# A change to a kernel

A Trainium2 kernel in Tile. Each change is traced through the code before it is run; then its result is given, and at the end why.

## The inputs

From the reference program:

~~~python
kernel_name = 'mk_adaln_attn_ffn_d1_seqx_r8_38d985'
~~~

The reference program's inputs, by name, type and shape:

~~~text
x: float32 [128, 32, 512]
itok_B_0_15: int32 [128]
itok_B_3_7: int32 [128]
L0_cond_weights: float32 [16, 32, 32]
L0_attn_w_qkv: float32 [1536, 512]
L0_attn_q_ln_w: float32 [512]
L0_attn_q_ln_b: float32 [512]
L0_attn_k_ln_w: float32 [512]
L0_attn_k_ln_b: float32 [512]
L0_attn_w_out: float32 [512, 512]
L0_cond2_weight: float32 [8, 512, 512]
L0_ffn_gate_w: float32 [512, 8]
L0_ffn_up_w: float32 [512, 1024]
L0_ffn_down_w: float32 [1024, 512]
L0_ffn_fc1_w: float32 [512, 256]
L0_ffn_fc2_w: float32 [256, 512]
L0_ffn_expert_w: float32 [256, 256]
L0_ffn_ln_gamma: float32 [512]
L0_ffn_ln_beta: float32 [512]
~~~

## The kernel

This version passes the check below.

~~~python
from contextlib import ExitStack
import numpy as np
import concourse.bass as bass
import concourse.tile as tile
from concourse import mybir
from concourse.bass import ds, ts
from concourse.masks import make_identity
from concourse._compat import with_exitstack
F32 = mybir.dt.float32
I32 = mybir.dt.int32
AF = mybir.ActivationFunctionType
ALU = mybir.AluOpType
AX = mybir.AxisListType
P = 128
B, S, D = 128, 32, 512
H, HD = 32, 16
NT = B * S
NTILE = NT // P
SEQ = P // S
DC = D // P
HC = H // DC
HQ = HC // 2
INT = 1024
FC = INT // P
LAT = 256
LC = LAT // P
NE = 8
NA = 8
NCOND = 16
GRP = 2
ROUT = (0, NE + D // 2, NE + D)
CLIP = 8.0
EPS = 1e-5
NEG = -1.0e30
@with_exitstack
def adaln_attn_ffn(
    ctx: ExitStack,
    tc: tile.TileContext,
    x: bass.AP,
    cond: bass.AP,
    adapter: bass.AP,
    cond_w: bass.AP,
    w_qkvT: bass.AP,
    ln_cols: bass.AP,
    w_outT: bass.AP,
    adapt_w: bass.AP,
    gate_w: bass.AP,
    up_w: bass.AP,
    down_w: bass.AP,
    fc1T: bass.AP,
    fc2_w: bass.AP,
    expertT: bass.AP,
    gamma: bass.AP,
    beta: bass.AP,
    attn_bias: bass.AP,
    masks: bass.AP,
    out: bass.AP,
):
    nc = tc.nc
    const = ctx.enter_context(tc.tile_pool(name="const", bufs=1))
    ps = ctx.enter_context(tc.tile_pool(name="ps", bufs=8, space=bass.MemoryType.PSUM))
    def bank(name):
        return ps.tile([P, 512], F32, tag="ps", name=name)
    ident = const.tile([P, P], F32, name="ident")
    make_identity(nc, ident)
    eps = const.tile([P, 1], F32, name="eps")
    nc.gpsimd.memset(eps, EPS)
    cond_b = const.tile([P, NTILE], I32, name="cond_b")
    nc.sync.dma_start(
        out=cond_b, in_=cond.unsqueeze(1).broadcast_to([SEQ, S, NTILE])
    )
    msk = const.tile([P, SEQ + HC], F32, name="msk")
    nc.scalar.dma_start(out=msk, in_=masks)
    chan = const.tile([P, NTILE], I32, name="chan")
    for j in range(SEQ):
        nc.gpsimd.iota(
            chan[j * S : (j + 1) * S, :], pattern=[[0, NTILE]], base=0, channel_multiplier=1
        )
    rows = const.tile([P, NTILE], I32, name="rows")
    nc.vector.scalar_tensor_tensor(
        out=rows, in0=cond_b, scalar=float(S), in1=chan, op0=ALU.mult, op1=ALU.add
    )
    m_seq = msk[:, 0:SEQ]
    m_half = const.tile([P, HQ], F32, name="m_half")
    nc.vector.tensor_tensor(
        out=m_half, in0=msk[:, SEQ : SEQ + HQ], in1=msk[:, SEQ + HQ : SEQ + HC], op=ALU.add
    )
    ids = const.tile([1, B], I32, name="ids")
    wqkv_sb = const.tile([P, DC, 3 * D], F32, name="wqkv_sb")
    lnc = const.tile([P, 4, DC], F32, name="lnc")
    qaff = const.tile([P, 2, DC], F32, name="qaff")
    bias_sb = const.tile([P, H * S], F32, name="bias_sb")
    wout_sb = const.tile([P, DC, D], F32, name="wout_sb")
    rout_sb = const.tile([P, DC, ROUT[2]], F32, name="rout_sb")
    up_sb = const.tile([P, DC, INT], F32, name="up_sb")
    down_sb = const.tile([P, FC, D], F32, name="down_sb")
    gam_sb = const.tile([P, D], F32, name="gam_sb")
    bet_sb = const.tile([P, D], F32, name="bet_sb")
    xp = ctx.enter_context(tc.tile_pool(name="xp", bufs=6))
    wp = ctx.enter_context(tc.tile_pool(name="wp", bufs=8))
    w1 = ctx.enter_context(tc.tile_pool(name="w1", bufs=1))
    w2 = ctx.enter_context(tc.tile_pool(name="w2", bufs=2))
    hp = ctx.enter_context(tc.tile_pool(name="hp", bufs=FC + 2))
    sm = ctx.enter_context(tc.tile_pool(name="sm", bufs=4))
    dram = ctx.enter_context(tc.tile_pool(name="dram", bufs=2, space=bass.MemoryType.DRAM))
    tiles = {}
    pairs = {}
    exp_t = wp.tile([P, LC, LAT], F32, tag="adw", name="exp_t")
    nc.scalar.dma_start(out=exp_t, in_=expertT.rearrange("(c p) f -> p c f", p=P))
    fc2_t = wp.tile([P, LC, D], F32, tag="adw", name="fc2_t")
    nc.scalar.dma_start(out=fc2_t, in_=fc2_w.rearrange("(c p) f -> p c f", p=P))
    fc1_t = w2.tile([P, LC, D], F32, tag="hT2", name="fc1_t")
    e2 = w2.tile([P, LC, D], F32, tag="hT2", name="e2")
    def routed_inner(l):
        pe2 = bank(f"pe2_{l}")
        for m in range(LC):
            nc.tensor.matmul(
                pe2, lhsT=exp_t[:, m, ts(l, P)], rhs=fc2_t[:, m, :],
                start=(m == 0), stop=(m == LC - 1),
            )
        nc.scalar.copy(e2[:, l, :], pe2)
    def routed_outer(c):
        pro = bank(f"pro_{c}")
        for l in range(LC):
            for g in range(DC):
                nc.tensor.matmul(
                    pro[ts(g, S), :],
                    lhsT=fc1_t[:, l, g * P + c * S : g * P + (c + 1) * S], rhs=e2[:, l, :],
                    start=(l == 0), stop=(l == LC - 1),
                )
        nc.scalar.copy(rout_sb[:, c, NE:], pro)
    def rstd_of(mv, n, name):
        std = sm.tile([P, n], F32, tag=f"std{n}", name=f"std_{name}")
        nc.scalar.activation(std, mv[:, :, 1], AF.Sqrt, bias=eps)
        r = sm.tile([P, n], F32, tag=f"rstd{n}", name=f"rstd_{name}")
        nc.vector.reciprocal(r, std)
        return r
    def load(t):
        x_t = xp.tile([P, D], F32, tag="x", name=f"x_{t}")
        nc.sync.dma_start(out=x_t, in_=x[ts(t, P), :])
        cw = sm.tile([P, S], F32, tag="cw", name=f"cw_{t}")
        nc.gpsimd.indirect_dma_start(
            out=cw,
            out_offset=None,
            in_=cond_w,
            in_offset=bass.IndirectOffsetOnAxis(ap=rows[:, t : t + 1], axis=0),
        )
        tiles[t] = {"x": x_t, "cw": cw}
    last_adapter_dma = []
    def load_adapters(t):
        loads, regs = nc.values_load_multi_w_load_instructions(
            ids[0:1, ts(t, SEQ)], engines=[mybir.EngineType.SP], min_val=0, max_val=NA - 1
        )
        for ins in loads if last_adapter_dma else ():
            tc.add_manual_dep(
                ins.ins, last_adapter_dma[-1].ins.name,
                mybir.DependencyInfo(
                    mybir.DependencyClass.NoSync, mybir.DependencyReason.DATA
                ),
                reason="registers",
            )
        halves = []
        for half in range(2):
            row = []
            for j in range(SEQ):
                w = wp.tile([P, 2, D], F32, tag="adw", name=f"adw_{t}_{half}_{j}")
                dma = nc.sync.dma_start(
                    out=w.rearrange("p c o -> p (c o)"),
                    in_=adapt_w[ds(regs[j], 1), half, :, :].rearrange("a p f -> (a p) f"),
                )
                last_adapter_dma[:] = [dma]
                row.append(w)
            halves.append(row)
        tiles[t]["adw"] = halves
    def mix(t):
        s = tiles[t]
        blk = w2.tile([P, SEQ, S], F32, tag="blk", name=f"blk_{t}")
        nc.gpsimd.tensor_tensor(
            out=blk,
            in0=s["cw"].unsqueeze(1).broadcast_to([P, SEQ, S]),
            in1=m_seq.unsqueeze(2).broadcast_to([P, SEQ, S]),
            op=ALU.mult,
        )
        pxc = bank(f"pxc_{t}")
        for c in range(DC):
            nc.tensor.matmul(
                pxc[:, ts(c, P)], lhsT=s["x"][:, ts(c, P)],
                rhs=blk.rearrange("p a b -> p (a b)"), start=True, stop=True,
            )
        s["xcT"] = w1.tile([P, DC, P], F32, tag="xcT", name=f"xcT_{t}")
        nc.scalar.copy(s["xcT"].rearrange("p c n -> p (c n)"), pxc)
    def project(t, i, chunks=range(DC)):
        s = tiles[t]
        if chunks[0] == 0:
            if i == 0:
                s["qk"] = w2.tile([P, 2, D], F32, tag="qk", name=f"qk_{t}")
                s["v"] = w2.tile([P, D], F32, tag="v", name=f"v_{t}")
                s["mv"] = sm.tile([P, 2, 2], F32, tag="mv2", name=f"mv_{t}")
            s["pp", i] = bank(f"pqkv_{t}_{i}")
        for c in chunks:
            nc.tensor.matmul(
                s["pp", i], lhsT=s["xcT"][:, c, :], rhs=wqkv_sb[:, c, ts(i, D)],
                start=(c == 0), stop=(c == DC - 1),
            )
        if chunks[-1] < DC - 1:
            return
        nc.vector.tensor_scalar(
            out=s["qk"][:, i, :] if i < 2 else s["v"], in0=s["pp", i],
            scalar1=-CLIP, scalar2=CLIP, op0=ALU.max, op1=ALU.min,
        )
        if i < 2:
            st = sm.tile([P, 6], F32, tag="st", name=f"st_{t}_{i}")
            nc.vector.bn_stats(out=st, in_=s["qk"][:, i, :])
            nc.vector.bn_aggr(out=s["mv"][:, i, :], in_=st)
    def normalise(t):
        s = tiles[t]
        r = rstd_of(s["mv"], 2, f"qk_{t}")
        for i in range(2):
            nc.vector.tensor_scalar(
                out=s["qk"][:, i, :], in0=s["qk"][:, i, :],
                scalar1=s["mv"][:, i, 0:1], scalar2=r[:, i : i + 1],
                op0=ALU.subtract, op1=ALU.mult,
            )
    last_flip = []
    def after(ins, first):
        tc.add_manual_dep(
            ins.ins, first.ins.name,
            mybir.DependencyInfo(mybir.DependencyClass.NoSync, mybir.DependencyReason.DATA),
            reason="order",
        )
    def swap(srcs, name):
        n = len(srcs)
        blocks = w1.tile([P, DC, n, DC, S], F32, tag=f"blocks{n}", name=f"blocks_{name}")
        out = (w1 if n == 1 else w2).tile([P, SEQ, n, DC, S], F32, tag=f"T{n}", name=f"T_{name}")
        for k, src in enumerate(srcs):
            last_flip[:] = [nc.vector.transpose(
                out=blocks[:, :, k], in_=src.rearrange("p (c i d) -> p i c d", c=DC, i=DC)
            )]
        away = dram.tile([SEQ, S, DC, n * P], F32, tag=f"away{n}", name=f"away_{name}")
        nc.sync.dma_start(
            out=away.rearrange("j d i n -> (j d) (i n)"),
            in_=blocks.rearrange("p i k c n -> p (i k c n)"),
        )
        for i in range(DC):
            nc.sync.dma_start(
                out=out[ts(i, S)].rearrange("p j k c n -> p j (k c n)"),
                in_=away[:, :, i].rearrange("j d n -> d j n"),
            )
        return out
    def flat(src, name):
        pt = bank(f"pt_{name}")
        for c in range(DC):
            nc.tensor.transpose(pt[:, ts(c, P)], src[:, ts(c, P)], ident)
        return pt.rearrange("p (c j n) -> p j c n", c=DC, j=SEQ)
    def turn(t):
        s = tiles[t]
        if t < 2 * GRP:
            s["T"] = w2.tile([P, SEQ, 2, DC, S], F32, tag="T2", name=f"T_qk_{t}")
            s["raw"] = [flat(s["qk"][:, i, :], f"{t}_{i}") for i in range(2)]
        else:
            s["T"] = swap([s["qk"][:, i, :] for i in range(2)], f"qk_{t}")
            s["raw"] = [s["T"][:, :, i] for i in range(2)]
    def scale(t):
        s = tiles[t]
        q, k = s["T"][:, :, 0], s["T"][:, :, 1]
        s["kx"] = w1.tile([P, DC, SEQ, HQ, S], F32, tag="kx", name=f"kx_{t}")
        for c in range(DC):
            nc.scalar.activation(
                k[:, :, c], s["raw"][1][:, :, c], AF.Identity,
                bias=lnc[:, 3, c : c + 1], scale=lnc[:, 2, c : c + 1],
            )
            kx = nc.vector.tensor_tensor(
                out=s["kx"][:, c],
                in0=k[:, :, c].unsqueeze(2).broadcast_to([P, SEQ, HQ, S]),
                in1=m_half.unsqueeze(1).unsqueeze(3).broadcast_to([P, SEQ, HQ, S]),
                op=ALU.mult,
            )
            if c == 0 and last_flip:
                after(kx, last_flip[-1])
        for c in range(DC):
            nc.scalar.activation(
                q[:, :, c], s["raw"][0][:, :, c], AF.Identity,
                bias=qaff[:, 1, c : c + 1], scale=qaff[:, 0, c : c + 1],
            )
    def scores(t):
        s = tiles[t]
        s["s"] = w1.tile([P, H, S], F32, tag="s", name=f"s_{t}")
        banks = [bank(f"psc_{t}_{r}") for r in range(2)]
        for c in range(DC):
            for b in range(SEQ):
                for r in range(2):
                    rows_r = slice(r * P // 2, (r + 1) * P // 2)
                    nc.tensor.matmul(
                        banks[r][ts(b, S), ts(c, HQ * S)],
                        lhsT=s["T"][rows_r, b, 0, c],
                        rhs=s["kx"][rows_r, c, b].rearrange("p h k -> p (h k)"),
                        start=True, stop=True,
                    )
        for r in range(2):
            nc.vector.tensor_tensor(
                out=s["s"].rearrange("p (c r h) k -> p r c (h k)", c=DC, r=2)[:, r],
                in0=banks[r].rearrange("p (c n) -> p c n", c=DC),
                in1=bias_sb.rearrange("p (c r n) -> p r c n", c=DC, r=2)[:, r],
                op=ALU.add,
            )
    def exponent(t):
        s = tiles[t]
        mx = sm.tile([P, H], F32, tag="mx", name=f"mx_{t}")
        nc.vector.tensor_reduce(out=mx, in_=s["s"], axis=AX.X, op=ALU.max)
        nc.gpsimd.tensor_tensor(
            out=s["s"], in0=s["s"], in1=mx.unsqueeze(2).broadcast_to([P, H, S]),
            op=ALU.subtract,
        )
        s_flat = s["s"].rearrange("p h k -> p (h k)")
        nc.scalar.activation(s_flat, s_flat, AF.Exp)
    def share(t):
        s = tiles[t]
        den = sm.tile([P, H], F32, tag="den", name=f"den_{t}")
        nc.vector.tensor_reduce(out=den, in_=s["s"], axis=AX.X, op=ALU.add)
        rden = sm.tile([P, H], F32, tag="rden", name=f"rden_{t}")
        nc.vector.reciprocal(rden, den)
        nc.gpsimd.tensor_tensor(
            out=s["s"], in0=s["s"], in1=rden.unsqueeze(2).broadcast_to([P, H, S]), op=ALU.mult
        )
    def flip(t):
        s = tiles[t]
        s["pT"] = w1.tile([P, H, S], F32, tag="pT", name=f"pT_{t}")
        nc.vector.transpose(
            out=s["pT"].rearrange("p h q -> p (h q)"),
            in_=s["s"].rearrange("p h k -> p (h k)"),
        )
    def spread(t):
        s = tiles[t]
        s["vx"] = []
        for half in range(2):
            vx = w2.tile([P, H // 2, SEQ, HD], F32, tag="vx", name=f"vx_{t}_{half}")
            nc.gpsimd.tensor_tensor(
                out=vx,
                in0=s["v"][:, ts(half, D // 2)].rearrange("p (h d) -> p h d", d=HD).unsqueeze(2)
                .broadcast_to([P, H // 2, SEQ, HD]),
                in1=m_seq.unsqueeze(1).unsqueeze(3).broadcast_to([P, H // 2, SEQ, HD]),
                op=ALU.mult,
            )
            s["vx"].append(vx)
    def weigh(t):
        s = tiles[t]
        po = bank(f"po_{t}")
        for h in range(H):
            nc.tensor.matmul(
                po[ts(h % 4, S), :].rearrange(
                    "p (e b i d) -> p e i b d", e=DC, b=SEQ, d=HD
                )[:, h // 8, h // 4 % 2],
                lhsT=s["pT"][:, h, :],
                rhs=s["vx"][h // (H // 2)][:, h % (H // 2)],
                start=True, stop=True,
            )
        s["aT"] = w1.tile([P, DC, SEQ, S], F32, tag="aT", name=f"aT_{t}")
        nc.vector.transpose(
            out=s["aT"].rearrange("p e b q -> p (e b q)"), in_=po
        )
    def attend(t):
        s = tiles[t]
        pw = bank(f"pw_{t}")
        for g in range(4):
            nc.tensor.matmul(
                pw, lhsT=s["aT"][:, g].rearrange("p b q -> p (b q)"), rhs=wout_sb[:, g, :],
                start=(g == 0), stop=(g == 3),
            )
        nc.vector.tensor_tensor(out=s["x"], in0=s["x"], in1=pw, op=ALU.add)
    def turn_x(t):
        s = tiles[t]
        if t <= GRP:
            s["xT"] = w1.tile([P, SEQ, 1, DC, S], F32, tag="T1", name=f"T_x_{t}")[:, :, 0]
            nc.scalar.copy(s["xT"], flat(s["x"], f"{t}_x"))
        else:
            s["xT"] = swap([s["x"]], f"x_{t}")[:, :, 0]
        nc.gpsimd.tensor_tensor(out=s["x"], in0=s["x"], in1=bet_sb, op=ALU.add)
    def adapt(t):
        s = tiles[t]
        if t % GRP == 0:
            pairs[t // GRP] = {
                "hT": w2.tile([P, DC, GRP * P], F32, tag="hT2", name=f"hT2_{t}"),
                "acts": [],
            }
        pad = bank(f"pad_{t}")
        for j in range(SEQ):
            for c in range(DC):
                for g in range(DC):
                    nc.tensor.matmul(
                        pad[ts(g, S), ts(j, P)], lhsT=s["xT"][:, j, c],
                        rhs=s["adw"][c // 2][j][:, c % 2, ts(g, P)],
                        start=(c == 0), stop=(c == DC - 1),
                    )
        nc.vector.transpose(
            out=pairs[t // GRP]["hT"][:, :, ts(t % GRP, P)].rearrange(
                "p e (j n) -> p e j n", j=SEQ
            ),
            in_=pad.rearrange("p (j e d) -> p e j d", j=SEQ, d=S),
        )
    def route(t, half):
        s = tiles[t]
        hT = pairs[t // GRP]["hT"]
        n = ROUT[half + 1] - ROUT[half]
        pr = bank(f"pr_{t}_{half}")
        for c in range(DC):
            nc.tensor.matmul(
                pr[:, :n], lhsT=hT[:, c, ts(t % GRP, P)],
                rhs=rout_sb[:, c, ROUT[half] : ROUT[half + 1]],
                start=(c == 0), stop=(c == DC - 1),
            )
        if half == 0:
            top = sm.tile([P, 8], F32, tag="top", name=f"top_{t}")
            nc.vector.max(out=top, in_=pr[:, :NE])
            s["gs"] = sm.tile([P, 1], F32, tag="gs", name=f"gs_{t}")
            nc.vector.tensor_tensor(out=s["gs"], in0=top[:, 0:1], in1=top[:, 1:2], op=ALU.add)
            s["y"] = w2.tile([P, D], F32, tag="y", name=f"y_{t}")
            nc.scalar.activation(s["y"][:, : n - NE], pr[:, NE:n], AF.Copy, scale=s["gs"])
        else:
            nc.scalar.activation(s["y"][:, D - n :], pr[:, :n], AF.Copy, scale=s["gs"])
    def up(g, f):
        pair = pairs[g]
        pu = bank(f"pu_{g}_{f}")
        for c in range(DC):
            nc.tensor.matmul(
                pu[:, : GRP * P], lhsT=up_sb[:, c, ts(f, P)], rhs=pair["hT"][:, c, :],
                start=(c == 0), stop=(c == DC - 1),
            )
        a = hp.tile([P, GRP * P], F32, tag="act", name=f"act_{g}_{f}")
        nc.scalar.activation(a, pu[:, : GRP * P], AF.Relu)
        nc.gpsimd.tensor_tensor(out=a, in0=a, in1=a, op=ALU.mult)
        pair["acts"].append(a)
    def down(t, quarter):
        s = tiles[t]
        if quarter == 0:
            s["pd"] = bank(f"pd_{t}")
        for f in range(2 * quarter, 2 * quarter + 2):
            nc.tensor.matmul(
                s["pd"], lhsT=pairs[t // GRP]["acts"][f][:, ts(t % GRP, P)],
                rhs=down_sb[:, f, :], start=(f == 0), stop=(f == FC - 1),
            )
    def total(t):
        s = tiles[t]
        y = s["y"]
        nc.vector.tensor_tensor(out=y, in0=y, in1=s["pd"], op=ALU.add)
        st = sm.tile([P, 6], F32, tag="st", name=f"stf_{t}")
        nc.vector.bn_stats(out=st, in_=y)
        mv = s["mvf"] = sm.tile([P, 1, 2], F32, tag="mv1", name=f"mvf_{t}")
        nc.vector.bn_aggr(out=mv[:, 0, :], in_=st)
    def finish(t):
        s = tiles.pop(t)
        y, mv = s["y"], s["mvf"]
        r = rstd_of(mv, 1, f"f_{t}")
        nc.vector.scalar_tensor_tensor(
            out=y, in0=y, scalar=mv[:, 0, 0:1], in1=gam_sb, op0=ALU.subtract, op1=ALU.mult
        )
        nc.vector.scalar_tensor_tensor(
            out=y, in0=y, scalar=r, in1=s["x"], op0=ALU.mult, op1=ALU.add
        )
        eng = nc.sync if t >= NTILE - GRP else nc.gpsimd
        eng.dma_start(out=out[ts(t, P), :], in_=y)
    load(0)
    for cols in ((0, 1), (2,)):
        for c in range(DC):
            for i in cols:
                nc.sync.dma_start(
                    out=wqkv_sb[:, c, ts(i, D)], in_=w_qkvT[c * P : (c + 1) * P, ts(i, D)]
                )
    load(1)
    for l in range(LC):
        routed_inner(l)
    mix(0)
    for c in range(DC):
        for i in range(2):
            project(0, i, (c,))
    normalise(0)
    project(0, 2)
    nc.sync.dma_start(out=lnc, in_=ln_cols)
    nc.vector.tensor_scalar_mul(qaff, lnc[:, 0:2, :], float(HD) ** -0.5)
    nc.sync.dma_start(out=fc1_t, in_=fc1T.rearrange("(c p) f -> p c f", p=P))
    nc.sync.dma_start(out=bias_sb, in_=attn_bias)
    nc.sync.dma_start(out=ids, in_=adapter)
    load(2)
    for i in range(DC):
        nc.sync.dma_start(
            out=wout_sb[ts(i, S), :, :], in_=w_outT[:, i, :].rearrange("(e r) o -> r e o", r=S)
        )
    load_adapters(0)
    load(3)
    nc.sync.dma_start(out=bet_sb, in_=beta.broadcast_to([P, D]))
    for g in range(DC):
        nc.sync.dma_start(
            out=rout_sb[ts(g, S), :, :NE], in_=gate_w[:, g, :].rearrange("(e d) n -> d e n", d=S)
        )
    for g in range(DC):
        nc.sync.dma_start(
            out=up_sb[ts(g, S), :, :],
            in_=up_w[g * P : (g + 1) * P, :].rearrange("(e d) f -> d e f", d=S),
        )
    mix(1)
    project(1, 0)
    turn(0)
    scale(0)
    spread(0)
    project(1, 1)
    routed_outer(0)
    routed_outer(1)
    scores(0)
    exponent(0)
    normalise(1)
    routed_outer(2)
    routed_outer(3)
    turn(1)
    project(1, 2)
    share(0)
    mix(2)
    project(2, 0)
    scale(1)
    flip(0)
    project(2, 1)
    weigh(0)
    spread(1)
    scores(1)
    attend(0)
    exponent(1)
    normalise(2)
    project(2, 2)
    turn_x(0)
    turn(2)
    mix(3)
    project(3, 0)
    share(1)
    adapt(0)
    load_adapters(1)
    nc.sync.dma_start(out=down_sb, in_=down_w.rearrange("(c p) f -> p c f", p=P))
    nc.sync.dma_start(out=gam_sb, in_=gamma.broadcast_to([P, D]))
    flip(1)
    project(3, 1)
    weigh(1)
    spread(2)
    scale(2)
    route(0, 0)
    attend(1)
    normalise(3)
    route(0, 1)
    turn_x(1)
    turn(3)
    adapt(1)
    def when(ok, step, *args):
        if ok:
            step(*args)
    for t in range(GRP, NTILE + GRP):
        here, ahead = t < NTILE, t + 1 < NTILE
        g = t // GRP - 1
        def fill(i):
            if t % GRP == 0:
                up(g, i)
            else:
                down(g * GRP + i // 4, i % 4)
        when(t + 2 < NTILE, load, t + 2)
        when(here, load_adapters, t)
        more = ahead and t > GRP
        when(more, mix, t + 1)
        when(here, scores, t)
        when(here, exponent, t)
        when(t > GRP and t % GRP == 0, finish, t - GRP - 1)
        when(more, project, t + 1, 0)
        when(here, share, t)
        when(more, project, t + 1, 1)
        when(here, flip, t)
        when(more, normalise, t + 1)
        when(more, turn, t + 1)
        fill(0)
        fill(1)
        when(t > GRP, route, t - GRP, 0)
        fill(2)
        if not more:
            fill(3)
        if t == GRP:
            fill(4)
            project(t + 1, 2)
        when(here, weigh, t)
        if t == GRP:
            fill(5)
        when(t > GRP, route, t - GRP, 1)
        when(here, attend, t)
        if t == GRP:
            fill(6)
        when(here, turn_x, t)
        if more:
            project(t + 1, 2)
            fill(3)
        when(t % GRP, total, g * GRP)
        when(t % GRP, finish, g * GRP)
        when(ahead, spread, t + 1)
        if t > GRP:
            fill(4)
        when(ahead, scale, t + 1)
        if t > GRP:
            fill(5)
            fill(6)
        fill(7)
        when(t % GRP, total, g * GRP + 1)
        when(here, adapt, t)
    finish(NTILE - 1)
def _attn_bias():
    m = np.arange(1, H + 1, dtype=np.float32) * np.float32(8.0 / H)
    slopes = np.float32(1.0) / np.power(np.float32(2.0), m)
    pos = np.arange(S)
    rel = pos[None, :] - pos[:, None]
    one = np.where(
        rel[:, None, :] <= 0,
        slopes[None, :, None] * rel[:, None, :].astype(np.float32),
        np.float32(NEG),
    ).astype(np.float32)
    return np.tile(one.reshape(S, H * S), (SEQ, 1))
def _masks():
    p = np.arange(P)
    seq = (p[:, None] // S == np.arange(SEQ)[None, :]).astype(np.float32)
    head = (p[:, None] // HD == np.arange(HC)[None, :]).astype(np.float32)
    return np.concatenate([seq, head], axis=1)
def kernel(
    x, itok_B_0_15, itok_B_3_7, L0_cond_weights, L0_attn_w_qkv, L0_attn_q_ln_w, L0_attn_q_ln_b,
    L0_attn_k_ln_w, L0_attn_k_ln_b, L0_attn_w_out, L0_cond2_weight, L0_ffn_gate_w, L0_ffn_up_w,
    L0_ffn_down_w, L0_ffn_fc1_w, L0_ffn_fc2_w, L0_ffn_expert_w, L0_ffn_ln_gamma, L0_ffn_ln_beta,
):
    import concourse.bacc as bacc
    from concourse.bass_utils import run_bass_kernel_spmd
    cols = np.stack(
        [np.asarray(a).reshape(DC, P).T
         for a in (L0_attn_q_ln_w, L0_attn_q_ln_b, L0_attn_k_ln_w, L0_attn_k_ln_b)],
        axis=1,
    )
    ad = np.asarray(L0_cond2_weight).transpose(0, 2, 1).reshape(NA, 2, 2, P, D)
    ad = ad.transpose(0, 1, 3, 2, 4).reshape(NA, 2, P, 2 * D)
    wo = np.asarray(L0_attn_w_out).T.reshape(H // 4, 4, HD, D)
    wo = wo.transpose(0, 2, 1, 3).reshape(P, 4, D)
    ins = {
        "x": np.asarray(x).reshape(NT, D),
        "cond": np.asarray(itok_B_0_15).reshape(NTILE, SEQ).T,
        "adapter": np.asarray(itok_B_3_7).reshape(1, B),
        "cond_w": np.asarray(L0_cond_weights).reshape(NCOND * S, S),
        "w_qkvT": np.asarray(L0_attn_w_qkv).T,
        "ln_cols": cols,
        "w_outT": wo,
        "adapt_w": ad,
        "gate_w": np.asarray(L0_ffn_gate_w).reshape(DC, P, NE).transpose(1, 0, 2),
        "up_w": np.asarray(L0_ffn_up_w),
        "down_w": np.asarray(L0_ffn_down_w),
        "fc1T": np.asarray(L0_ffn_fc1_w).T,
        "fc2_w": np.asarray(L0_ffn_fc2_w),
        "expertT": np.asarray(L0_ffn_expert_w).T,
        "gamma": np.asarray(L0_ffn_ln_gamma).reshape(1, D),
        "beta": np.asarray(L0_ffn_ln_beta).reshape(1, D),
        "attn_bias": _attn_bias(),
        "masks": _masks(),
    }
    nc = bacc.Bacc("TRN2", target_bir_lowering=False, num_devices=1)
    arrays, args = {}, []
    for name, a in ins.items():
        a = np.ascontiguousarray(a)
        arrays[f"in_{name}"] = a
        args.append(
            nc.dram_tensor(f"in_{name}", a.shape, mybir.dt.from_np(a.dtype), kind="ExternalInput").ap()
        )
    out = nc.dram_tensor("out", (NT, D), F32, kind="ExternalOutput").ap()
    with tile.TileContext(nc) as tc:
        adaln_attn_ffn(tc, *args, out)
    r = run_bass_kernel_spmd(nc, [arrays], core_ids=[0])
    return r.results[0]["out"].reshape(B, S, D)
~~~

## The check

Each version is built for the chip and then run in the instruction-level simulator with its race detector on. The run must end, and the outputs must be finite and agree with the reference within bounds. A version can fail by a data race, a semaphore race, a deadlock, NaN or inf, wrong values, a read of memory that it has not written, or a refusal by the build. The simulator fills memory that was never written with NaN and refuses most reads of bytes that still belong to an earlier tile. Tile gives a tile its slot at its first write; tiles of one tag take their slots in the order in which the code first writes them, while other ready work may be reordered; a deadlock over slots is found when the kernel is built. The race detector takes semaphore waits and drains, with what follows from them, as order. Queue order serves between TensorE's matmuls and transposes, except in the row-tile case below; on another engine it does not order a compute instruction's write after an earlier compute instruction's read, whatever the distance. It also counts as data races, when nothing orders them, two engines on one PSUM bank and 32-partition quadrant, reads included; two matmuls from different row tiles of one tiling mode into one bank and quadrant; and two Pool instructions in which different Q7 cores both read or both write the same 16 partitions, the cores being counted from each operand's start partition. A wait on an engine's compute instruction covers its earlier compute instructions. Most reads of SBUF or PSUM bytes last written under another tensor's name are refused, padding included.

## Change 1, to the kernel above

~~~diff
--- before.py
+++ after.py
@@ -96,7 +96,7 @@
     down_sb = const.tile([P, FC, D], F32, name="down_sb")
     gam_sb = const.tile([P, D], F32, name="gam_sb")
     bet_sb = const.tile([P, D], F32, name="bet_sb")
-    xp = ctx.enter_context(tc.tile_pool(name="xp", bufs=6))
+    xp = ctx.enter_context(tc.tile_pool(name="xp", bufs=7))
     wp = ctx.enter_context(tc.tile_pool(name="wp", bufs=8))
     w1 = ctx.enter_context(tc.tile_pool(name="w1", bufs=1))
     w2 = ctx.enter_context(tc.tile_pool(name="w2", bufs=2))
@@ -231,7 +231,7 @@
     def swap(srcs, name):
         n = len(srcs)
         blocks = w1.tile([P, DC, n, DC, S], F32, tag=f"blocks{n}", name=f"blocks_{name}")
-        out = (w1 if n == 1 else w2).tile([P, SEQ, n, DC, S], F32, tag=f"T{n}", name=f"T_{name}")
+        out = w1.tile([P, SEQ, n, DC, S], F32, tag=f"T{n}", name=f"T_{name}")
         for k, src in enumerate(srcs):
             last_flip[:] = [nc.vector.transpose(
                 out=blocks[:, :, k], in_=src.rearrange("p (c i d) -> p i c d", c=DC, i=DC)
@@ -255,7 +255,7 @@
     def turn(t):
         s = tiles[t]
         if t < 2 * GRP:
-            s["T"] = w2.tile([P, SEQ, 2, DC, S], F32, tag="T2", name=f"T_qk_{t}")
+            s["T"] = w1.tile([P, SEQ, 2, DC, S], F32, tag="T2", name=f"T_qk_{t}")
             s["raw"] = [flat(s["qk"][:, i, :], f"{t}_{i}") for i in range(2)]
         else:
             s["T"] = swap([s["qk"][:, i, :] for i in range(2)], f"qk_{t}")
@@ -369,7 +369,7 @@
         nc.vector.tensor_tensor(out=s["x"], in0=s["x"], in1=pw, op=ALU.add)
     def turn_x(t):
         s = tiles[t]
-        if t <= GRP:
+        if t < GRP:
             s["xT"] = w1.tile([P, SEQ, 1, DC, S], F32, tag="T1", name=f"T_x_{t}")[:, :, 0]
             nc.scalar.copy(s["xT"], flat(s["x"], f"{t}_x"))
         else:
@@ -486,6 +486,7 @@
         )
     load_adapters(0)
     load(3)
+    load(4)
     nc.sync.dma_start(out=bet_sb, in_=beta.broadcast_to([P, D]))
     for g in range(DC):
         nc.sync.dma_start(
@@ -529,78 +530,67 @@
     mix(3)
     project(3, 0)
     share(1)
+    scale(2)
     adapt(0)
     load_adapters(1)
     nc.sync.dma_start(out=down_sb, in_=down_w.rearrange("(c p) f -> p c f", p=P))
     nc.sync.dma_start(out=gam_sb, in_=gamma.broadcast_to([P, D]))
     flip(1)
+    scores(2)
+    exponent(2)
     project(3, 1)
     weigh(1)
     spread(2)
-    scale(2)
     route(0, 0)
+    normalise(3)
     attend(1)
-    normalise(3)
+    share(2)
+    turn(3)
+    scale(3)
+    turn_x(1)
+    flip(2)
     route(0, 1)
-    turn_x(1)
-    turn(3)
-    adapt(1)
     def when(ok, step, *args):
         if ok:
             step(*args)
     for t in range(GRP, NTILE + GRP):
-        here, ahead = t < NTILE, t + 1 < NTILE
+        here, ahead, two = t < NTILE, t + 1 < NTILE, t + 2 < NTILE
         g = t // GRP - 1
         def fill(i):
             if t % GRP == 0:
                 up(g, i)
             else:
                 down(g * GRP + i // 4, i % 4)
-        when(t + 2 < NTILE, load, t + 2)
+        when(t + 3 < NTILE, load, t + 3)
+        when(t <= NTILE, adapt, t - 1)
+        when(ahead, scores, t + 1)
+        when(here, weigh, t)
         when(here, load_adapters, t)
-        more = ahead and t > GRP
-        when(more, mix, t + 1)
-        when(here, scores, t)
-        when(here, exponent, t)
+        when(ahead, exponent, t + 1)
         when(t > GRP and t % GRP == 0, finish, t - GRP - 1)
-        when(more, project, t + 1, 0)
-        when(here, share, t)
-        when(more, project, t + 1, 1)
-        when(here, flip, t)
-        when(more, normalise, t + 1)
-        when(more, turn, t + 1)
+        when(t > GRP, route, t - GRP, 0)
+        when(two, mix, t + 2)
         fill(0)
+        when(two, project, t + 2, 0)
+        when(ahead, share, t + 1)
+        when(two, project, t + 2, 1)
+        when(ahead, flip, t + 1)
+        when(two, normalise, t + 2)
+        when(two, turn, t + 2)
+        when(here, attend, t)
+        when(here, turn_x, t)
         fill(1)
-        when(t > GRP, route, t - GRP, 0)
         fill(2)
-        if not more:
-            fill(3)
-        if t == GRP:
-            fill(4)
-            project(t + 1, 2)
-        when(here, weigh, t)
-        if t == GRP:
-            fill(5)
+        fill(3)
+        when(t % GRP, total, g * GRP)
+        when(ahead, project, t + 1, 2)
+        when(ahead, spread, t + 1)
+        when(t % GRP, finish, g * GRP)
+        when(two, scale, t + 2)
         when(t > GRP, route, t - GRP, 1)
-        when(here, attend, t)
-        if t == GRP:
-            fill(6)
-        when(here, turn_x, t)
-        if more:
-            project(t + 1, 2)
-            fill(3)
-        when(t % GRP, total, g * GRP)
-        when(t % GRP, finish, g * GRP)
-        when(ahead, spread, t + 1)
-        if t > GRP:
-            fill(4)
-        when(ahead, scale, t + 1)
-        if t > GRP:
-            fill(5)
-            fill(6)
-        fill(7)
+        for i in range(4, 8):
+            fill(i)
         when(t % GRP, total, g * GRP + 1)
-        when(here, adapt, t)
     finish(NTILE - 1)
 def _attn_bias():
     m = np.arange(1, H + 1, dtype=np.float32) * np.float32(8.0 / H)
~~~

### Trace

1. The diff in order.
 - `xp` goes from 6 to 7 slots of tag "x" (2 KiB each).
 - Tag "T2" moves from `w2` (2 slots) to `w1` (1 slot), in `swap` and in `turn`.
 - `turn_x` uses PE transposes for t < 2, where it was t <= 2.
 - `load(4)` is added to the prologue.
 - Prologue: `scale(2)`, `scores(2)`, `exponent(2)`, `share(2)`, `flip(2)` and `scale(3)` are pulled in, and `adapt(1)` moves to the loop.
 - Loop: the pipeline runs one tile deeper, with `load` t+3, `adapt` t-1, `scores`/`exponent`/`share`/`flip` t+1, `mix`/`project` 0 and 1/`normalise`/`turn`/`scale` t+2. `project(t + 1, 2)` and `spread(t + 1)` stay at t+1.
 The tags "xcT", "kx", "s", "pT", "vx", "v", "qk", "y", "hT2", "adw", "cw" and the eight PSUM slots of "ps" keep their counts.

2. Space. Tag "x" adds 2048 bytes per partition. One T2 tile is 4·2·4·32·4 = 4096 bytes, and one slot fewer removes 4096. The net is 2048 bytes less, so space does not get tighter.

3. "x" slots. `load(t+3)` at trip t=2 makes x_5, so tiles 0..5 are live: six. At t=3, x_6 makes seven. `finish(0)` comes in trip 3 through `when(t % GRP, finish, g * GRP)`, so at t=4 tiles 1..7 are live: seven. `finish(1)` comes in trip 4, and at t=5 tiles 2..8 are live. Seven slots suffice. "cw": cw_4 needs cw_0, last read by `mix(0)`, which stands well before `load(4)`. This closes.

4. "T2" with one slot. T_qk_t is first written in `scale(t)` for t < 4, by the activation into `k[:, :, c]`, and in `swap` afterwards. It is last read in `scores(t)`. Code order: scale 0, scores 0, scale 1, scores 1, scale 2, scores 2, scale 3, then in trip 2 `scores(3)` before `turn(4)`, and in trip 3 `scores(4)` before `turn(5)`. Each tile is read out before the next is written. "kx" follows the same sequence through `scale` and `scores`.

5. "s" and "pT". s_t lives from `scores(t)` to `flip(t)`. Prologue: `flip(1)`, `scores(2)`, `flip(2)`; trip 2: `scores(3)`, `flip(3)`. pT: `flip(2)` in the prologue, `weigh(2)` in trip 2 before `flip(3)`. Both stay within one slot.

6. "T1", "adw", "vx". xT: `adapt(0)` precedes `turn_x(1)`; `adapt(1)` in trip 2 precedes `turn_x(2)`. adw: `load_adapters(2)` follows `adapt(1)`, and the eight slots hold one tile's eight halves. vx: `weigh(2)` precedes `spread(3)`. These close too. `hT2`: `adapt(1)` stands before the first `up(0, 0)`, so both halves of the pair are written before they are read.

7. "xcT" is next: `s["xcT"] = w1.tile([P, DC, P], F32, tag="xcT", ...)`, and `w1` has `bufs=1`. It is written by `nc.scalar.copy(...)` in `mix(t)`, and read by `project(t, 0)`, `project(t, 1)` and `project(t, 2)`. Prologue: mix 1, project (1,0), (1,1), (1,2); mix 2, project (2,0), (2,1), (2,2); mix 3, project (3,0), (3,1). No `project(3, 2)` appears in the prologue; the prologue ends with xcT_3 live.

8. Trip t=2 for "xcT": `two` is 4 < 32, so `when(two, mix, t + 2)` runs `mix(4)`, then `project(4, 0)` and `project(4, 1)`. Only further down does `when(ahead, project, t + 1, 2)` run `project(3, 2)`, whose matmuls read `s["xcT"]` of tile 3. The question is whether xcT_4 can get its slot while xcT_3 has that reader outstanding. The one slot belongs to xcT_3 until all its accessors are done, the four matmuls of `project(3, 2)` among them. So the copy in `mix(4)` waits for `project(3, 2)`.

9. Could the scheduler put `project(3, 2)` ahead, since its operands `wqkv_sb` and xcT_3 are ready? Its output is `bank("pqkv_3_2")`, tag "ps", first written by its first matmul. Tiles of one tag are first written in code order. The "ps" tile pqkv_4_0 is first written by `project(4, 0)`, earlier in the code. So the first write of pqkv_3_2 must follow that of pqkv_4_0.
 pqkv_4_0's first matmul has `lhsT=s["xcT"][:, 0, :]` of tile 4, so it needs the copy in `mix(4)`.
 The ring is: copy of `mix(4)` waits for the xcT slot; the slot waits for `project(3, 2)`; that waits for its place in tag "ps" behind `project(4, 0)`; that waits for the copy of `mix(4)`. The number of free banks does not matter, because the order alone closes the ring.

10. Does the old order have the same shape? In the old loop, trip 2 has `more` false, so no `mix`, and it runs `project(3, 2)`. Trip 3 runs `mix(4)`, project (4,0), (4,1) and (4,2) in one trip. xcT_t is therefore always fully read before xcT_{t+1} is written. The change splits the three projections across two trips with the next `mix` between them. Trip 3 repeats it: `mix(5)` stands before `project(4, 2)`. The last trip with `two`, t=29, has `mix(31)` before `project(30, 2)`.

11. Remaining places, briefly. `v`: v_3 is first written in trip 2 and v_4 in trip 3, with `spread` after each, within two slots. "y": `finish(0)` in trip 3 and `finish(1)` in trip 4 before `route(2, 0)`; y_0 and y_1 fill two slots. `turn_x(2)` now takes `swap`, whose n=1 tile was already in `w1` under "T1". None of these adds a fault.

12. Weighing. The single xcT slot is asked for by tile 4 while tile 3 still has a reader that comes later in code order, and that reader's PSUM tile is queued behind one depending on xcT_4. The cycle holds on every schedule and appears while slots are assigned, before anything runs. Space and the other tags closed. The forecast is a deadlock over slots found at the build.

Verdict before the run: it deadlocks (chance of passing: 3 in 100).

### Result

The version deadlocked.

~~~text
DeadlockException: Deadlock detected!
Tile xcT_4_1138 (needed by I-1139, InstTensorCopy from kernel.py::191) is waiting for a slot of tag 'xcT' of pool 'w1' (bufs=1); all of that tag's slots are held by xcT_3_617.
Tile blk_7_2227 (needed by I-2228, InstTensorTensor from kernel.py::178) is waiting for a slot of tag 'blk' of pool 'w2' (bufs=2); all of that tag's slots are held by blk_5_1500, blk_6_1852.
Tile cw_11_3089 (needed by I-3092, InstDMACopy from kernel.py::142) is waiting for a slot of tag 'cw' of pool 'sm' (bufs=4); all of that tag's slots are held by cw_10_2743, cw_7_1635, cw_8_2016, cw_9_2362.
Tile adw_3_0_0_1469 (needed by I-1470, InstDMACopy from kernel.py::167) is waiting for a slot of tag 'adw' of pool 'wp' (bufs=8); all of that tag's slots are held by adw_2_0_0_1111, adw_2_0_1_1113, adw_2_0_2_1115, adw_2_0_3_1117, adw_2_1_0_1119, adw_2_1_1_1121, adw_2_1_2_1123, adw_2_1_3_1125.
Tile x_7_1633 (needed by I-1634, InstDMACopy from kernel.py::140) is waiting for a slot of tag 'x' of pool 'xp' (bufs=7); all of that tag's slots are held by x_0_118, x_1_136, x_2_197, x_3_260, x_4_266, x_5_930, x_6_1287.
If the tiles on a line above must be live at the same time, raise bufs= for their tag or give some of them another tag.
  line 656, in kernel: with tile.TileContext(nc) as tc:
~~~

## Trying a fix

Steps 8 and 9 found it: xcT_4, asked for by the copy in `mix(4)` (I-1139), waits on xcT_3 in `w1` with bufs=1, still owed to `project(3, 2)`. Two slots keep the new order; the blk, cw, adw and x waits stand behind this.

~~~diff
--- before.py
+++ after.py
@@ -188,5 +188,5 @@
                 rhs=blk.rearrange("p a b -> p (a b)"), start=True, stop=True,
             )
-        s["xcT"] = w1.tile([P, DC, P], F32, tag="xcT", name=f"xcT_{t}")
+        s["xcT"] = w2.tile([P, DC, P], F32, tag="xcT", name=f"xcT_{t}")
         nc.scalar.copy(s["xcT"].rearrange("p c n -> p (c n)"), pxc)
     def project(t, i, chunks=range(DC)):
~~~

With two slots xcT_4 is written beside xcT_3, and xcT_5 in trip 3 needs only xcT_3, read out by `project(3, 2)` in trip 2. The second slot costs 2048 bytes per partition, which with "x" up 2048 and "T2" down 4096 returns the total to that of the passing kernel. In code order every other tag frees its slot before its next first write. A race in the deeper order, hidden until now by the deadlock, is the remaining risk. Chance of passing: 85 in 100.

The patched version passed the check.

The pass confirms that a second xcT slot removes the deadlock and that no race hidden behind it shows in the check; the patched version was not run on a chip. The patch cures the fault and keeps the deeper pipeline, giving up only the 2048 bytes that the change had saved. Another place to mend, not run, would be `project(t + 1, 2)` moved ahead of `mix(t + 2)` in the loop.

## Why change 1 failed

The check states one half of the deciding rule: tiles of one tag are first written in code order. The other half is that a slot stays held until its tile's last reader is done. Spare PSUM banks therefore cannot let `project(3, 2)` overtake `project(4, 0)`. Before the change, one `xcT` slot was enough because every `mix` came, in code order, after all three projections of the tile before it.

On a chip. The build stops while the instructions are being ordered, so no program exists and nothing reaches a chip.

The trace in hindsight. The cause was the right one. Steps 8 and 9 decided it. The ordering over "ps" in step 9 rests on the check's stated rule; the message has no "ps" line, which agrees with "The number of free banks does not matter". The patched version leaves the tag "ps" and the code order alone and still passes, so a second xcT slot alone opens the ring.

Step 1 is false in one item: it lists `scale(2)` among the calls that "are pulled in", but `scale(2)` already stood in the prologue after `spread(2)` and only moved up. Recounted, the seven "x" slots of step 3 and the 4096 bytes of step 2 hold.

To carry over. When a loop is pipelined one tile deeper, check for each tag of n slots whether all readers of a tile still come, in code order, before the first write of the tile n later. A reader left behind that write (here `project(t + 1, 2)` after `mix(t + 2)`, with n = 1) is not yet a fault, since ready work may be reordered. It deadlocks when the reader in turn waits for the later tile, directly or, as here, through the order of first writes of another tag, and no other slot of the tag can come free. Then one more slot for the tag, or moving the reader ahead of that write, can cure it.
